# Moving the evacuation of the sorted column row from ScalarE to VectorE, with later waits for it on TensorE and ScalarE and a shifted row exponential

A Trainium2 kernel in raw Bass, reviewed for correctness before it was run.

## The reference

~~~python
import numpy as np
import jax
import jax.numpy as jnp
def _softmax(x, axis=-1):
    return jax.nn.softmax(x, axis=axis)
def _gelu(x):
    return jax.nn.gelu(x, approximate=True)
def _silu(x):
    return jax.nn.silu(x)
def _sigmoid(x):
    return jax.nn.sigmoid(x)
def _layernorm(x, axis=-1, eps=1e-05):
    m = jnp.mean(x, axis=axis, keepdims=True)
    v = jnp.var(x, axis=axis, keepdims=True)
    return (x - m) / jnp.sqrt(v + eps)
def _scatter_add(tgt, idx, src, axis=0):
    return tgt.at[idx].add(src)
def _segment_sum(src, seg, n):
    return jax.ops.segment_sum(src, seg, n)
kernel_name = 'mk_adj_resnorm_d1_adj_r2_5f6a17'
def setup_inputs(seed: int=0):
    np.random.seed(seed)
    _w = jnp.asarray
    def _rec_inputs():
        import jax
        import jax.numpy as jnp
        _gk = jax.random.key(seed)
        x = -9.806e-05 + 1 * jax.random.normal(jax.random.fold_in(_gk, 1), (2048, 128), jnp.float32)
        _a = jax.random.bernoulli(jax.random.fold_in(_gk, 2), 0.00195312, (2048, 2048))
        _a = jnp.logical_or(_a, jnp.swapaxes(_a, -1, -2))
        _a = jnp.logical_or(_a, jnp.eye(2048, dtype=bool))
        _af = _a.astype(jnp.float32)
        _af = _af * jax.random.uniform(jax.random.fold_in(_gk, 3), (2048, 2048), jnp.float32, 0.05, 1)
        adj = _af
        return (x, adj)
    x, adj = _rec_inputs()
    def _L0_gnn_setup():
        import jax, jax.numpy as jnp
        import numpy as np
        N_NODE = 2048
        N_FEA_IN = 128
        N_FEA_OUT = 128
        key = jax.random.key(seed)
        k_x, k_a, k_w, k_att = jax.random.split(key, 4)
        stdv_w = 1.0 / np.sqrt(N_FEA_OUT)
        stdv_a = 1.0 / np.sqrt(2 * N_FEA_OUT)
        X = jax.random.normal(k_x, (N_NODE, N_FEA_IN), dtype=jnp.float32)
        A = jax.random.uniform(k_a, (N_NODE, N_NODE), dtype=jnp.float32)
        W = jax.random.uniform(k_w, (N_FEA_IN, N_FEA_OUT), minval=-stdv_w, maxval=stdv_w, dtype=jnp.float32)
        a = jax.random.uniform(k_att, (1, 2 * N_FEA_OUT), minval=-stdv_a, maxval=stdv_a, dtype=jnp.float32)
        return {'X': X, 'A': A, 'W': W, 'a': a}
    _L0_gnn_all = _L0_gnn_setup()
    _L0_gnn_in = {k: v for k, v in _L0_gnn_all.items() if k in ('W', 'a')}
    del _L0_gnn_all
    return {'x': x, 'adj': adj, 'L0_gnn_W': _L0_gnn_in['W'], 'L0_gnn_a': _L0_gnn_in['a']}
def reference(x, adj, L0_gnn_W, L0_gnn_a):
    import jax
    import jax.numpy as jnp
    def _L0_gnn_ref(X, A, W, a):
        import jax, jax.numpy as jnp
        import numpy as np
        N_NODE = 2048
        N_FEA_IN = 128
        N_FEA_OUT = 128
        XW = jnp.matmul(X, W)
        f = W.shape[1]
        s_col = jnp.matmul(XW, a[0, :f])
        s_row = jnp.matmul(XW, a[0, f:])
        Z1 = jax.nn.leaky_relu(s_row[:, None] + s_col[None, :], negative_slope=0.01)
        den = jnp.exp(Z1)
        num = jnp.matmul(A, den)
        att = jnp.where(num != 0, den / jnp.where(num != 0, num, 1.0), 0.0)
        H = jnp.matmul(A, jnp.matmul(att, XW))
        return H
    x = _layernorm(x + _L0_gnn_ref(x, adj, L0_gnn_W, L0_gnn_a), axis=-1)
    return x
_drawn_inputs = setup_inputs
def setup_inputs(seed=0):
    import zlib
    import numpy as np
    out = dict(_drawn_inputs(seed))
    spreads = {}
    factors = {}
    for name, (base, spread) in spreads.items():
        noise = np.random.default_rng([zlib.crc32(name.encode()), seed]).standard_normal(out[name].shape)
        drawn = base * np.exp(spread * noise) if base else spread * noise
        out[name] = jnp.asarray(drawn.astype(out[name].dtype))
    for name, factor in factors.items():
        out[name] = (out[name] * factor).astype(out[name].dtype)
    return out
~~~

## The kernel before

This version passed the check below.

Parts that the change does not touch are left out, as marked.

~~~python
import concourse.bass as bass
from concourse import mybir
from contextlib import ExitStack
import numpy as np
P = 128
W = 512
FEAT = 128
SLOPE = 0.01
EPS = 1e-5
NONE = 30000.0
TINY = 1e-18
NODES = 2048
NB = NODES // P
NS = 2 * NB - 1
BATCH = ((0, 8), (8, 16), (16, 20), (20, 24), (24, 28), (28, NS))
EARLY = 3
LOGS_AT = {2: 3, 5: 4, 9: 5}
EXPS_AT = {3: 3, 6: 4, 10: 5}
LOWS_AT = {3: 3, 7: 4, 11: 5}
WEIGHTS_AT = {1: 1, 4: 2, 8: 3}
CROW = 9
AHEAD = 6
IDLE_FROM = 11
OWN_CASTS = 1
CAST_AT = ((1,), (2,), (3,), (4, 5), (6,), (7, 8), (9,), (10, 11), (12,), (13,), (14,), (15,))
ACT_CASTS = (5, 8, 11)
LRING = 3
RING = 5
OWN = 10
AHOT = 9
LAG = 2
XG = 4
SUMS_AT = ((), (0,), (1,), (2,), (3,), (4,), (5, 6), (7,), (8, 9), (10,), (11, 12), (13,), (14,), (15,), (), ())
HALVED = NB - 1
LAST = 2 * NB + NB - HALVED
ITEMS = ([(t // NB, t % NB, 0, 2) for t in range(NB + HALVED)]
         + [(1, J, c, 1) for c in range(2) for J in range(HALVED, NB)])
FULL = NB + HALVED
PARTS = ((0, 4), (4, 4), (8, 4), (12, 2), (14, 1), (15, 1))
R = 128
R2 = 96
SUMROWS = 7 * NB
DSCALE = 8 * float(np.log(2.0))
# ... lines 44 to 52 left out
def graph_attention_layernorm(nc, xT, x, adjT, w, wT, a2, cst, before, ids, out):
# ... lines 54 to 58 left out
    ALU = mybir.AluOpType
    ACT = mybir.ActivationFunctionType
    AX = mybir.AxisListType
    N = NODES
    NC = N // W
    H = N // 2
    NG = 3
    ctx = ExitStack()
    with ctx:
        def sb(name, shape, dt=F32):
            return ctx.enter_context(nc.sbuf_tensor(name, shape, dt))
        def sem(name):
            return ctx.enter_context(nc.semaphore(name))
        def dram(name, shape, dt=F32):
            return nc.dram_tensor(name, shape, dt, kind="Internal").ap()
        A = sb("A", [P, 2, NB, 2, H], F16)
        stage = sb("stage", [P, NG * H])
        rrow = sb("rrow", [P, N])
        crow = sb("crow", [P, N])
        D = sb("D", [P, 2, NS, P], F16)
        xws = sb("xws", [P, N])
# ... lines 80 to 83 left out
        E = sb("E", [P, NB, R], F16)
# ... lines 85 to 157 left out
        BT = rrow
        Bn = crow[:, :].bitcast(F16).rearrange("p (b d f) -> p b d f", b=NB, d=2)
        B16 = D[:, :, :, :].rearrange("p a s j -> p (a s j)")[:, 0:2 * N].rearrange("p (b d f) -> p b d f", b=NB, d=2)
        xs = stage[:, 0:N]
        y = crow[:, :].rearrange("p (b f) -> p b f", b=NB)
        d_xw = dram("d_xw", [N, FEAT])
        d_b = dram("d_b", [N, 2 * FEAT], F16)
        def of_block(b):
            return (b // 3, b % 3 * (FEAT + 1)) if b < 12 else (5 + (b - 12) // 2, b % 2 * (FEAT + 1))
        ps = ctx.enter_context(nc.psum_tensor("ps", [P, 8, W], F32))
        num = [ps[:, c, :] for c in range(NC)]
        num2 = [ps[:, 2 * i:2 * i + 2, :].rearrange("p c w -> p (c w)") for i in range(2)]
        sum_bank = [2, 3, 6, 7]
        by_column = [ps[:, b, 0:4 * SUMROWS].rearrange("p (i b g) -> p i b g", i=4, b=NB) for b in (6, 7)]
        turned = crow[:, 0:8 * SUMROWS].rearrange("p (c i g b) -> p c i g b", c=2, i=4, g=7)
        bt = [ps[:, NC + c, :] for c in range(NC)]
        names = """b_late warm_sb p_rst rst_sb slot_hot p_slot in_w in_x0 in_x1 in_x2 in_x3 in_ws in_c p_wa wa_sb p_row p_col r_even r_odd rcol_sb ccol_sb p_xw xw_sb xw_out
            const ramp flags flags_used flags_sum own vals_r vals_c pv where low_places far hots_act hots_c tot tot_sb upto cmp_lohi p_lohi cmp_slots p_slots hots p_place perm_r perm_c rs_ready cs_ready thr hot p_pre top p_top rowtop cmax crow_t crow_sb
            slots_ready mask_ready hi_done hi_late hi_dve lo_dve e_zero e_hi e_ready p_sums sums_hi sums_sb
            m_ready e_exp v d_z d_exp d_lo bias_ready w_exp w_hi w_lo num_ready
# ... lines 178 to 180 left out
        S = {n: sem(n) for n in names}
# ... lines 182 to 192 left out
        def num_of(t):
            return num2[t % 2] if t < FULL else num[half_bank(t)]
        def read_before(t):
            if t < FULL:
                return t - 1
            i = t - FULL
            return FULL - 1 + i // 2 if i < 4 else FULL + i - 3
        def in_halves(t):
            return NB <= t < FULL - 2
        def wide(t):
            return W * ITEMS[t][3]
        def batch(i):
            s0, s1 = BATCH[i]
            z = zlate[:, 0:(s1 - s0) * P] if i >= 2 else tmp[:, i * H:(i + 1) * H]
            return (z, [D[:, d, s0:s1, :].rearrange("p s j -> p (s j)") for d in range(2)], s1)
        @block.sync
# ... lines 209 to 232 left out
        def _(pool):
# ... lines 234 to 254 left out
            def values(i, col, n, done):
                nc.gpsimd.tensor_scalar(vals[:, i, :, 0:2], idt[:, :, :], 1.0 if i else 2.0, None, ALU.mult).then_inc(S["pv"], 1)
                nc.gpsimd.tensor_copy(vals[:, i, :, 2], col[:, :]).then_inc(S["pv"], 1)
                pool.wait_ge(S["pv"], n + 2)
# ... lines 259 to 292 left out
            for b in range(NB):
                if b % 4 == 0 and b != 4:
                    pool.wait_ge(S["b_lo"], max(b // 4, 1))
                nc.gpsimd.indirect_dma_start(
                    out=d_b, out_offset=bass.IndirectOffsetOnAxis(ap=ranku[:, b:b + 1], axis=0),
                    in_=Bn[:, b, :, :].rearrange("p d f -> p (d f)"), in_offset=None).then_inc(S["b_out" if b < NB - 2 else "b_late"], 16)
        def h_block(b):
            if b == NB - 1:
                return ps[:, 0, 0:2 * P]
            return ps[:, b // 2, b % 2 * 2 * P:(b % 2 + 1) * 2 * P]
        def h_sums(b0, n, d):
            if n == 1:
                return h_block(b0)[:, d * P:(d + 1) * P]
            return ps[:, b0 // 2:(b0 + n) // 2, :].rearrange("p c (i d f) -> p (c i) d f", i=2, d=2)[:, :, d, :]
        @block.tensor
        def _(pe):
            def keep_warm(count, bank):
                for _ in range(count):
                    nc.tensor.matmul(ps[:, bank, :], sums[:, 0:P], sums[:, 0:W], start=True, stop=True)
            pe.wait_ge(S["warm_sb"], 1)
            keep_warm(4, 5)
            pe.wait_ge(S["in_w"], 32)
            nc.tensor.matmul(bt[0][:, 0:2], wTs[:, :], a2s[:, :], start=True, stop=True).then_inc(S["p_wa"], 1)
            keep_warm(5, 5)
            pe.wait_ge(S["wa_sb"], 1)
            pe.wait_ge(S["const"], 4)
# ... lines 319 to 321 left out
            def columns_of_r():
                for b in range(NB):
                    if b % 4 == 0:
                        h, c = divmod(b // 4, 2)
                        pe.wait_ge(S["r_odd"] if c else S["r_even"], h + 1)
                    mm = nc.tensor.transpose(bt[3][:, 32 * b:32 * b + 32], rrow[0:32, b * P:(b + 1) * P], ident[0:32, 0:32])
                mm.then_inc(S["p_col"], 1)
            def rows_of_xw_c(b):
                bank, o = of_block(b)
                return nc.tensor.matmul(ps[:, bank, o:o + FEAT + 1], xTs[:, b * P:(b + 1) * P], xw_c, start=True, stop=True)
            for c in range(NC):
                rows_of(c)
# ... lines 334 to 351 left out
            def place_sorted(i):
                for b in range(NB):
                    if i:
                        pe.wait_ge(S["hots_c"], 1 + b // (NB // 2))
                    elif b >= AHOT:
                        pe.wait_ge(S["hots_act"], b - AHOT + 1)
                        pe.wait_ge(S["hots"], AHOT)
                    else:
                        pe.wait_ge(S["hots"], b + 1)
                    mm = nc.tensor.matmul(bt[1][:, 0:5 * NB], lowhot[:, b, :], moved[:, b, :, :].rearrange("p v h -> p (v h)"),
# ... lines 362 to 376 left out
            mm.then_inc(S["tot"], 1)
            keep_warm(4, 2)
            pe.wait_ge(S["tot_sb"], 1)
            nc.tensor.matmul(num[1][0:NB, 64:65], tri[0:NB, 0:NB], total, start=True, stop=False)
            nc.tensor.matmul(num[1][0:NB, 64:65], ident[0:NB, 0:NB], total, start=False, stop=True).then_inc(S["upto"], 1)
            keep_warm(4, 2)
            pe.wait_ge(S["cmp_lohi"], 1)
            pe.wait_ge(S["rst_sb"], 1)
# ... lines 385 to 388 left out
            nc.tensor.matmul(num[3][:, 64:64 + NS], ones16[0:NB - 1, :], slot_flags, start=True, stop=True).then_inc(S["p_slots"], 1)
            keep_warm(4, 2)
            pe.wait_ge(S["cs_ready"], 1)
            for b in range(NB):
# ... lines 393 to 400 left out
            def add_sums(n):
                wait_lo(pe, n)
                for c in range(2):
                    bank = sum_bank[c]
                    nc.tensor.matmul(ps[0:R, bank, :], E[:, n, :], A[:, 0, n, 0, c * W:(c + 1) * W],
                                     start=(n == 0), stop=False, skip_group_check=True)
                    mm = nc.tensor.matmul(ps[0:R2, bank, :], E[:, n, 0:R2], A[:, 0, n, 1, c * W:(c + 1) * W],
                                          start=False, stop=(n == NB - 1), skip_group_check=True)
                if n == NB - 1:
                    mm.then_inc(S["p_sums"], 1)
            def add_column_sums(b):
                wait_lo(pe, NB + b)
                for i in range(8):
                    to = by_column[i // 4][:, i % 4, b, :]
                    nc.tensor.matmul(to, A[:, 1, b, 0, i * P:(i + 1) * P], E[:, b, b:b + 6 * NB + 1:NB],
                                     start=True, stop=False, skip_group_check=True)
                    mm = nc.tensor.matmul(to[:, 0:6], A[:, 1, b, 1, i * P:(i + 1) * P], E[:, b, b:b + 5 * NB + 1:NB],
                                          start=False, stop=True, skip_group_check=True)
                if b == NB - 1:
                    mm.then_inc(S["p_columns"], 1)
            def turn_sums():
                for c in range(2):
                    pe.wait_ge(S["turned"], 2)
                    for i in range(4):
                        mm = nc.tensor.transpose(ps[0:SUMROWS, 6 + c, i * P:(i + 1) * P], turned[:, c, i, :, :].rearrange("p g b -> p (g b)"),
                                                 ident[:, :])
                    mm.then_inc(S["p_sums2"], 1)
            for n in range(NB):
                add_sums(n)
                if n >= IDLE_FROM:
                    for _ in range(4):
                        nc.tensor.matmul(num[0], E[:, 0, :], A[:, 0, 0, 0, 0:W], start=True, stop=True)
            pe.wait_ge(S["crow_sb"], 1)
            pe.wait_ge(S["d_lo"], 2)
            HW = W // 2
            def add_num(t):
                h, J, c0, nc_ = ITEMS[t]
                bank = (2 * (t % 2) if t < FULL else half_bank(t)) - c0
                cols = range(c0, c0 + nc_)
                lo = pe.value_load(lohi[0:1, 0, J:J + 1], min_val=0, max_val=NB - 1)
                hi1 = pe.value_load(lohi[0:1, 1, J:J + 1], min_val=1, max_val=NB)
                if J == 0 and h:
                    pe.wait_ge(S["sums_sb"], 4)
                if h == 0 and J and J % 4 == 0:
                    pe.wait_ge(S["w_lo"], J // 4 + 1)
                if h == 0 and J % 4 == 1:
                    pe.wait_ge(S["d_lo"], 3 + J // 4)
                if t >= 2:
                    pe.wait_ge(S["num_read"], read_before(t))
                for c in cols:
                    o = h * H + c * W
                    if t == 0:
                        nc.tensor.matmul(num[bank + c], ident[0:1, 1:1 + P // 2].bitcast(F16), E[0:1, 0:4, :].rearrange("p b r -> p (b r)"),
                                         start=True, stop=False, skip_group_check=True)
                        continue
                    nc.tensor.matmul(num[bank + c][:, 0:HW], wgt[0:SUMROWS, J * P:(J + 1) * P], sums[0:SUMROWS, o:o + HW],
                                     start=True, stop=False, skip_group_check=True)
                with pe.Fori(lo, hi1) as k:
                    slot = J + (NB - 1) - k
                    for d, a in ((0, 0), (0, 1), (1, 0)):
                        for c in cols:
                            nc.tensor.matmul(num[bank + c], D[:, d, bass.ds(slot, 1), :], A[:, h, bass.ds(k, 1), a, c * W:(c + 1) * W],
                                             start=False, stop=False, skip_group_check=True)
                if t == 0:
# ... lines 465 to 467 left out
                        o = h * H + c * W
                        nc.tensor.matmul(num[bank + c][:, 0:HW], wgt[0:SUMROWS, J * P:(J + 1) * P], sums[0:SUMROWS, o:o + HW],
                                         start=False, stop=False, skip_group_check=True)
                for c in cols:
                    o = h * H + c * W + HW
                    mm = nc.tensor.matmul(num[bank + c][:, HW:W], wgt[0:SUMROWS, J * P:(J + 1) * P], sums[0:SUMROWS, o:o + HW],
                                          start=False, stop=True, skip_group_check=True)
                mm.then_inc(S["num_ready"], 1)
            def add_bt(t):
                h, J, c0, nc_ = ITEMS[t]
                if h == 0 and J % XG == 0:
                    pe.wait_ge(S[f"xws_in{J // XG}"], 16 * XG)
                if in_halves(t):
                    pe.wait_ge(S["att_lo"], t - NB + 1)
                    pe.wait_ge(S["xw_lo"], 2)
                    for c in range(c0, c0 + nc_):
                        for i, (d, a) in enumerate(((0, 0), (1, 0), (0, 1))):
                            mm = nc.tensor.matmul(bt[2 * h + c], xw16[:, d, J, :], att16[t % 2][:, a, (c - c0) * W:(c - c0 + 1) * W],
                                                  start=(J == 0 and i == 0), stop=False)
                        mm.then_inc(S["bt_added"], 1)
                    return
                pe.wait_ge(S["att_ready"], t + 1)
                for c in range(c0, c0 + nc_):
                    nc.tensor.matmul(bt[2 * h + c], xws[:, J * FEAT:(J + 1) * FEAT], L_t[t % LRING][:, (c - c0) * W:(c - c0 + 1) * W],
                                     start=(J == 0), stop=(J == NB - 1)).then_inc(S["bt_added"], 1)
            def transpose_b(c, to):
                for b in range(4 * c, 4 * c + 4):
                    mm = nc.tensor.transpose(ps[:, to, (b % 4) * P:(b % 4 + 1) * P], BT[:, b * P:(b + 1) * P], ident[:, :])
                return mm
            for t in range(LAST):
                add_num(t)
                if t < NB:
                    for b in SUMS_AT[t]:
                        add_column_sums(b)
                if t == NB - 2:
                    turn_sums()
                if t >= LAG:
                    add_bt(t - LAG)
                if t == NB + LAG + 2:
                    pe.wait_ge(S["bt0_sb"], 1)
                    transpose_b(0, NC)
                    transpose_b(1, NC + 1).then_inc(S["b_t0"], 1)
            add_bt(LAST - 2)
            pe.wait_ge(S["b_lo"], 1)
            pe.wait_ge(S["bt_sb"], 1)
            transpose_b(2, NC).then_inc(S["b_t"], 1)
            add_bt(LAST - 1)
            pe.wait_ge(S["bt3_sb"], 1)
            transpose_b(3, NC + 1).then_inc(S["b_t"], 1)
            pe.wait_ge(S["b_out"], 16 * (NB - 2))
            keep_warm(14, 2)
            firsts = (*range(0, NB, 2), NB - 1)
            lasts = (*range(1, NB, 2), NB - 2)
            def add_h(i, k):
                c, o = i // 4, i % 4 * P
                if i == NB - 1:
                    to = h_block(i)[:, 0:P]
                    if k == 0:
                        nc.tensor.matmul(to, ident[:, :], xs[:, i * P:(i + 1) * P], start=True, stop=False, skip_group_check=True)
                    for d, a in ((0, 0), (1, 0), (0, 1)):
                        mm = nc.tensor.matmul(to, A[:, c // 2, k, a, c % 2 * W + o:c % 2 * W + o + P], B16[:, k, d, :],
                                              start=False, stop=(k == NB - 1 and a == 1), skip_group_check=True)
                    return mm
# ... lines 531 to 534 left out
            for b0, n in PARTS:
                for k0 in range(0, NB, 4 if b0 == 0 else NB):
                    if b0 == 0:
                        pe.wait_ge(S[f"b_in{k0 // 4}"], 16)
                    for i in range(b0, b0 + n):
                        if i == NB - 1:
                            pe.wait_ge(S["var"], 1)
                            pe.wait_ge(S["x_in"], 16)
                        for k in range(k0, k0 + (4 if b0 == 0 else NB)):
                            mm = add_h(i, k)
                mm.then_inc(S["h"], 1)
        @block.scalar
        def _(act):
            nc.scalar.preload_act_table_set("natural_log_exp_and_others")
            for c in (0, 2):
                act.wait_ge(S["p_row"], c + 1)
                nc.scalar.copy(rrow[:, c * W:(c + 1) * W], num[c]).then_inc(S["r_even"], 1)
            for b in range(OWN):
                act.wait_ge(S["flags"], b + 1)
# ... lines 554 to 557 left out
            act.wait_ge(S["ccol_sb"], 1)
            act.wait_ge(S["flags_sum"], OWN)
            for n, k, o, bank in ((4, 3, 0, 0), (2, 2, 12, 5)):
                nc.scalar.copy(stage[:, o * FEAT:(o + n * k) * FEAT].rearrange("p (c k f) -> p c k f", c=n, k=k),
                               ps[:, bank:bank + n, 0:k * (FEAT + 1)].rearrange("p c (k f) -> p c k f", k=k)[:, :, :, 0:FEAT]
                               ).then_inc(S["xw_sb"], 1)
            act.wait_ge(S["ramp"], 1)
            act.wait_ge(S["pv"], 2)
            act.wait_ge(S["low_places"], 1)
            for b in range(AHOT, NB):
                nc.scalar.activation(far[:, b - AHOT, :], ramp16[:, 0:P], ACT.Square, bias=place[:, 1, b:b + 1], scale=-1.0).then_inc(S["far"], 1)
            for b in range(AHOT, NB):
                act.wait_ge(S["far"], b - AHOT + 1)
                nc.scalar.activation(lowhot[:, b, :], far[:, b - AHOT, :], ACT.Relu, bias=onesr[:, 0:1], scale=-1.0).then_inc(S["hots_act"], 1)
            act.wait_ge(S["p_rst"], 1)
            act.wait_ge(S["tot"], 1)
            nc.scalar.copy(total, num[3][0:NB, 0:1]).then_inc(S["tot_sb"], 1)
            nc.scalar.mul(rst, num[0][0:NB, 0:P], 1.0 - SLOPE).then_inc(S["rst_sb"], 1)
            act.wait_ge(S["m_ready"], 1)
            nc.scalar.activation(eexp, rs[:, :], ACT.Exp, bias=sc[:, 0:1], scale=1.0 - SLOPE).then_inc(S["e_exp"], 1)
            nc.scalar.activation(ecol[:, :], rs[:, :], ACT.Exp, bias=sc[:, 1:2], scale=SLOPE).then_inc(S["e_exp"], 1)
            act.wait_ge(S["e_zero"], 4)
            Ef = E[:, :, :].rearrange("p b r -> p (b r)")
            for g in range(3):
                o = 32 * g
                nc.scalar.activation(Ef[:, o:o + (R + 1) * (NB - 1) + 1:R + 1], rs[:, :], ACT.Exp, bias=sc[:, 0:1],
                                     scale=1.0 - SLOPE).then_inc(S["e_hi"], 1)
            act.wait_ge(S["e_exp"], 2)
            def weights(g):
                if g:
                    act.wait_ge(S["d_lo"], g + 2)
                for j in range(4):
                    J = 4 * g + j
                    nc.scalar.activation(wx[g][:, j * P:(j + 1) * P], (crow if g else crow_ps)[:, J * P:(J + 1) * P], ACT.Exp, bias=wbias[:, J:J + 1],
                                         scale=cstt[:, 0:1]).then_inc(S["w_exp"], 1)
                act.wait_ge(S["w_exp"], 4 * (g + 1))
                nc.scalar.copy(wgt[:, g * W:(g + 1) * W], wx[g]).then_inc(S["w_hi"], 1)
            def high_part(n):
                act.wait_ge(S[f"g{n}"], 16)
                nc.scalar.activation(A[:, 0, n, 0, :], raw[n], ACT.Copy, scale=ecol[:, n:n + 1]).then_inc(S["hi_done"], 1)
            for n in range(CROW + 1):
                high_part(n)
            act.wait_ge(S["crow_t"], 1)
            crow_ps = ps[:, 4:8, :].rearrange("p c w -> p (c w)")
            act.wait_ge(S["slots_ready"], 1)
            def columns(s0, s1):
                return nc.values_load_multi_w_load_instructions(
                    jk[0:1, s0:s1], engines=[mybir.EngineType.Activation], min_val=0, max_val=(NB - 1) * P,
                    skip_runtime_bounds_check_because="a multiple of 128 below N")[1]
            jc = list(columns(0, BATCH[2][1]))
            def den_logs(i):
                z, _, s1 = batch(i)
                c_row = crow if i >= 2 else crow_ps
                if i > 2:
                    act.wait_ge(S["w_lo"], i - 1)
                for s in range(BATCH[i][0], s1):
                    o = (s - BATCH[i][0]) * P
                    nc.scalar.activation(z[:, o:o + P], c_row[:, bass.ds(jc[s], P)], ACT.Relu, bias=rslot[:, s:s + 1],
                                         scale=1.0 - SLOPE).then_inc(S["d_z"], 1)
            def den_exps(i):
                z, (hi16, _), s1 = batch(i)
                act.wait_ge(S["d_z"], s1)
                nc.scalar.activation(hi16, z, ACT.Exp, bias=sc[:, 5:6])
                nc.scalar.activation(z, z, ACT.Exp, bias=sc[:, 5:6]).then_inc(S["d_exp"], 1)
            act.wait_ge(S["cs_ready"], 1)
            nc.scalar.activation(cs[:, :], cs[:, :], ACT.Relu, bias=sc[:, 7:8]).then_inc(S["capped"], 1)
            act.wait_ge(S["capped"], 1)
            nc.scalar.activation(cfloor[:, :], cs[:, :], ACT.Exp, scale=SLOPE - 1.0).then_inc(S["floors"], 1)
            den_logs(0)
            for n in (CROW + 1, CROW + 2):
                high_part(n)
            den_logs(1)
            for n in range(CROW + 3, NB - OWN_CASTS):
                high_part(n)
            den_exps(0)
            den_exps(1)
            act.wait_ge(S["xw_out"], 16)
            act.wait_ge(S["mask_ready"], 1)
            weights(0)
            nc.scalar.copy(crow[:, :], crow_ps).then_inc(S["crow_sb"], 1)
            act.wait_ge(S["crow_sb"], 1)
            def split_sums(c):
                if c < 2:
                    act.wait_ge(S["p_sums"], 1)
                else:
                    act.wait_ge(S["p_sums2"], c - 1)
                nc.scalar.copy(sums[0:SUMROWS, c * W:(c + 1) * W], ps[0:SUMROWS, sum_bank[c], :]).then_inc(S["sums_hi"], 1)
            def exp_row(h):
                act.wait_ge(S["flags"], NB)
                nc.scalar.activation(rrow[:, h * H:(h + 1) * H], rrow[:, h * H:(h + 1) * H], ACT.Exp, bias=sc[:, 0:1],
                                     scale=1.0 - SLOPE).then_inc(S["er"], 1)
            for c in range(2):
                split_sums(c)
            den_logs(2)
            den_exps(2)
            exp_row(0)
            act.wait_ge(S["d_lo"], 2)
            act.wait_ge(S["bias_ready"], 1)
            act.wait_ge(S["w_lo"], 1)
            def b_out(c):
                act.wait_ge(S["b_t"], c - 1)
                nc.scalar.copy(Bn[:, 4 * c:4 * c + 4, 0, :], bt[c - 2].rearrange("p (b f) -> p b f", f=FEAT)).then_inc(S["b_sb"], 1)
            for t in range(LAST):
                J = ITEMS[t][1]
                L = L_t[t % LRING][:, 0:wide(t)]
                act.wait_ge(S["num_ready"], t + 1)
                if t >= LRING:
                    act.wait_ge(S["bt_added"], added_upto(t - LRING + 1))
                if t >= LRING and in_halves(t - LRING):
                    act.wait_ge(S["att_lo"], t - LRING - NB + 1)
                nc.scalar.activation(L, num_of(t), ACT.Square, scale=1.0 / 256).then_inc(S["sq_done"], 1)
                act.wait_ge(S["sq_done"], t + 1)
                nc.scalar.activation(L, L, ACT.Ln, bias=epst[:, 1:2]).then_inc(S["ln_done"], 1)
                if in_halves(t - 1):
                    act.wait_ge(S["att_ready"], t)
                    if t - 1 == NB:
                        act.wait_ge(S["p_columns"], 1)
                        act.wait_ge(S["lo_dve"], 2 * NB)
                    else:
                        act.wait_ge(S["bt_added"], added_upto(t - 2))
                    nc.scalar.copy(att16[(t - 1) % 2][:, 0, 0:W], L_t[(t - 1) % LRING][:, 0:W]).then_inc(S["att_hi"], 1)
                act.wait_ge(S["ln_done"], t + 1)
                nc.scalar.activation(L, L, ACT.Exp, bias=cs[:, J:J + 1], scale=-1.0).then_inc(S["exp_done"], 1)
                if 1 <= t <= len(CAST_AT) and CAST_AT[t - 1][-1] in ACT_CASTS:
                    b = CAST_AT[t - 1][-1]
                    act.wait_ge(S[f"g{b}"], 32)
                    wait_lo(act, NB + b - 1)
                    nc.scalar.activation(A[:, 1, b, 0, :], raw[NB + b], ACT.Copy, scale=ecol[:, b:b + 1]).then_inc(S["hi_late"], 1)
                if t == NB - 2:
                    for c in (2, 3):
                        split_sums(c)
                if t == NB - 3:
                    act.wait_ge(S["p_columns"], 1)
                    act.wait_ge(S["d_z"], NS)
                    act.wait_ge(S["w_exp"], NB)
                    for c in range(2):
                        nc.scalar.copy(turned[:, c, :, :, :], by_column[c].rearrange("p i b g -> p i g b")).then_inc(S["turned"], 1)
                if t == NB - 1:
                    exp_row(1)
                if t in (NB - 4, NB - 1):
                    g = int(t == NB - 1)
                    for i in range(2 * g, 2 * g + 2):
                        act.wait_ge(S[f"xws_in{i}"], 16 * XG)
                    nc.scalar.copy(xw16[:, 0, 8 * g:8 * g + 8, :], xws[:, g * H:(g + 1) * H].rearrange("p (b f) -> p b f", f=FEAT)
                                   ).then_inc(S["xw_hi"], 1)
                if t == NB + LAG:
                    act.wait_ge(S["bt_added"], 2 * NB)
                    nc.scalar.copy(BT[:, 0:H], ps[:, NC:NC + 2, :].rearrange("p c w -> p (c w)")).then_inc(S["bt0_sb"], 1)
                if t == NB + LAG + 3:
                    act.wait_ge(S["d_z"], NS)
                    act.wait_ge(S["w_exp"], NB)
                    act.wait_ge(S["b_t0"], 1)
                    nc.scalar.copy(Bn[:, 0:NB // 2, 0, :], ps[:, NC:NC + 2, :].rearrange("p c (b f) -> p (c b) f", f=FEAT)).then_inc(S["b0_sb"], 1)
                if t == 0:
                    jc.extend(columns(BATCH[2][1], NS))
                if t in WEIGHTS_AT:
                    weights(WEIGHTS_AT[t])
                if t in LOGS_AT:
                    den_logs(LOGS_AT[t])
                if t in EXPS_AT:
                    den_exps(EXPS_AT[t])
            b_out(2)
            act.wait_ge(S["bt_added"], 4 * NB)
            nc.scalar.copy(BT[:, 3 * W:N], bt[3]).then_inc(S["bt3_sb"], 1)
            b_out(3)
            for i, (b, n) in enumerate(PARTS):
                act.wait_ge(S["var"], i + 1)
                nc.scalar.activation(rstd[:, b:b + n], mv[:, b:b + n, 1], ACT.Sqrt, bias=epst[:, 0:1]).then_inc(S["std"], 1)
        @block.vector
        def _(dve):
            chain = [0]
            def link(ins):
                chain[0] += 1
                ins.then_inc(S["v"], 1)
                dve.wait_ge(S["v"], chain[0])
            V = nc.vector
            V.memset(sums[:, 0:W], 0.0).then_inc(S["warm_sb"], 1)
            dve.wait_ge(S["p_wa"], 1)
            V.tensor_copy(wa[:, :, :], bt[0][:, 0:2].unsqueeze(2).to_broadcast([P, 2, P])).then_inc(S["wa_sb"], 1)
            for c in (1, 3):
                dve.wait_ge(S["p_row"], c + 1)
                V.tensor_copy(rrow[:, c * W:(c + 1) * W], num[c]).then_inc(S["r_odd"], 1)
            def rank_step(b):
                if b >= RING:
                    dve.wait_ge(S["flags_used"], b - RING + 1)
                    dve.wait_ge(S["flags_sum"], min(b - RING + 1, OWN))
# ... lines 744 to 756 left out
            def mark_places(i, at):
# ... lines 758 to 760 left out
                link(V.tensor_tensor(highhot, split[:, 0, :].unsqueeze(2).to_broadcast([P, NB, NB]),
                                     ramp16[:, 0:NB].unsqueeze(1).to_broadcast([P, NB, NB]), ALU.is_equal))
                dve.wait_ge(S["vals_c" if i else "vals_r"], 1)
                V.tensor_tensor(moved, highhot.unsqueeze(2).to_broadcast([P, NB, 5, NB]),
                                vals[:, i, :, :].unsqueeze(3).to_broadcast([P, NB, 5, NB]), ALU.mult)
# ... lines 766 to 774 left out
            def fetch_places(i, out_col, done, ready):
# ... lines 776 to 778 left out
                if i == 0:
                    with nc.allow_low_precision(reason="whole numbers below 2 ** 12"):
                        link(V.tensor_reduce(perm[:, 0, 0, :], number, AX.X, ALU.add))
                    V.tensor_scalar(perm[:, 0, 1, :], perm[:, 0, 0, :], 1.0, None, ALU.add).then_inc(S[done], 1)
                else:
                    with nc.allow_low_precision(reason="whole numbers below 2 ** 12"):
                        V.tensor_reduce(perm[:, 1, 2, :], number, AX.X, ALU.add).then_inc(S[done], 1)
# ... lines 786 to 793 left out
            for b in range(NB):
                rank_step(b)
                if b == 10:
                    dve.wait_ge(S["p_xw"], 1)
                    V.tensor_copy(ccol[:, 0:12].rearrange("p (c k) -> p c k", c=4), ps[:, 0:4, FEAT:3 * (FEAT + 1):FEAT + 1])
                    V.tensor_copy(ccol[:, 12:NB].rearrange("p (c k) -> p c k", c=2), ps[:, 5:7, FEAT:2 * (FEAT + 1):FEAT + 1]
                                  ).then_inc(S["ccol_sb"], 1)
                if b == 11:
# ... lines 802 to 876 left out
            def residual(n):
                if n < NB - OWN_CASTS:
                    dve.wait_ge(S["hi_done"], n + 1)
                elif n - NB in ACT_CASTS:
                    dve.wait_ge(S["hi_late"], ACT_CASTS.index(n - NB) + 1)
                else:
                    dve.wait_ge(S["hi_dve"], n - NB + OWN_CASTS + 1 - sum(b < n - NB for b in ACT_CASTS))
                low_part(V, n).then_inc(S["lo_dve"], 1)
            def high_part(n):
                h, b = divmod(n, NB)
                dve.wait_ge(S[f"g{b}"], 16 * (h + 1))
                if h:
                    wait_lo(dve, n - 1)
                V.tensor_scalar(A[:, h, b, 0, :], raw[n], ecol[:, b:b + 1], None, ALU.mult).then_inc(S["hi_dve"], 1)
            scales()
            fetch_places(1, cs, "perm_c", "cs_ready")
            staircase()
            staircase_slots()
            def weights_low(g):
                dve.wait_ge(S["w_hi"], g + 1)
                V.tensor_tensor(wgt[64:R2, g * W:(g + 1) * W], wx[g][64:R2, :], wgt[64:R2, g * W:(g + 1) * W], ALU.subtract
                                ).then_inc(S["w_lo"], 1)
            residual(0)
            residual(1)
            slot_values()
            for n in range(2, NB - OWN_CASTS):
                residual(n)
            den_halves(0)
            for n in range(NB - OWN_CASTS, NB):
                high_part(n)
                residual(n)
            den_halves(1)
            weights_low(0)
            dve.wait_ge(S["floors"], 1)
            V.tensor_scalar(cs[:, :], cs[:, :], sc[:, 3:4], 1.0 - SLOPE, ALU.subtract, ALU.mult).then_inc(S["bias_ready"], 1)
            def split_sums(c):
                dve.wait_ge(S["sums_hi"], c + 1)
                V.tensor_tensor(sums[32:64, c * W:(c + 1) * W], ps[32:64, sum_bank[c], :], sums[32:64, c * W:(c + 1) * W],
                                ALU.subtract).then_inc(S["sums_sb"], 1)
            for c in range(2):
                split_sums(c)
            den_halves(2)
            high_part(NB + 0)
            residual(NB)
            def b_low(c):
                dve.wait_ge(S["b_sb"], c - 1)
                V.tensor_tensor(Bn[:, 4 * c:4 * c + 4, 1, :], bt[c - 2].rearrange("p (b f) -> p b f", f=FEAT), Bn[:, 4 * c:4 * c + 4, 0, :],
                                ALU.subtract).then_inc(S["b_lo"], 1)
            def bt_back(c):
                dve.wait_ge(S["bt_added"], added_upto(FULL + (NB - HALVED) * (c - 1)))
                V.tensor_copy(BT[:, c * W:(c + 1) * W], bt[c]).then_inc(S["bt_sb"], 1)
            for t in range(LAST):
                h, J = ITEMS[t][0:2]
                L = L_t[t % LRING][:, 0:wide(t)]
                J = ITEMS[t][1]
                o = h * H + ITEMS[t][2] * W
                if in_halves(t - 1):
                    dve.wait_ge(S["att_hi"], t - NB)
                    dve.wait_ge(S["att_hi2"], t - NB)
                    V.tensor_tensor(att16[(t - 1) % 2][:, 1, :], L_t[(t - 1) % LRING], att16[(t - 1) % 2][:, 0, :], ALU.subtract
                                    ).then_inc(S["att_lo"], 1)
                if t in (NB - 3, NB):
                    g = int(t == NB)
                    dve.wait_ge(S["xw_hi"], g + 1)
                    V.tensor_tensor(xw16[:, 1, 8 * g:8 * g + 8, :], xws[:, g * H:(g + 1) * H].rearrange("p (b f) -> p b f", f=FEAT),
                                    xw16[:, 0, 8 * g:8 * g + 8, :], ALU.subtract).then_inc(S["xw_lo"], 1)
                if t - 1 in WEIGHTS_AT:
                    weights_low(WEIGHTS_AT[t - 1])
                if 1 <= t <= len(CAST_AT) and CAST_AT[t - 1][-1] not in ACT_CASTS:
                    residual(NB + CAST_AT[t - 1][-1])
                if t == LAST - 1:
                    bt_back(2)
                dve.wait_ge(S["exp_done"], t + 1)
# ... lines 950 to 965 left out
                if t == NB + LAG + 3:
                    dve.wait_ge(S["b0_sb"], 1)
                    V.tensor_tensor(Bn[:, 0:NB // 2, 1, :], ps[:, NC:NC + 2, :].rearrange("p c (b f) -> p (c b) f", f=FEAT),
                                    Bn[:, 0:NB // 2, 0, :], ALU.subtract).then_inc(S["b_lo"], 1)
                if t in LOWS_AT:
# ... lines 971 to 984 left out
            for p, (b0, n) in enumerate(PARTS):
                dve.wait_ge(S["h"], p + 1)
                blocks = range(b0, b0 + n)
                if b0 == NB - 1:
                    rows = [h_block(b0)[:, 0:P]]
                else:
                    rows = [y[:, b, :] for b in blocks]
                    link(V.tensor_tensor(y[:, b0:b0 + n, :], xs[:, b0 * P:(b0 + n) * P].rearrange("p (b f) -> p b f", f=FEAT),
# ... lines 993 to 1005 left out
def kernel(x, adj, L0_gnn_W, L0_gnn_a):
# ... lines 1007 to 1022 left out
    args = [nc.dram_tensor(n, v.shape, mybir.dt.from_np(v.dtype), kind="ExternalInput").ap() for n, v in arrays.items()]
    args.append(nc.dram_tensor("out", x.shape, mybir.dt.float32, kind="ExternalOutput").ap())
# ... lines 1025 to 1028 left out
~~~

## The change

The change takes the 2048-column copy of the sorted column row out of ScalarE's critical path before the main loop and gives it to VectorE, in two halves counted by `crow_sb`. ScalarE's third batch of density logs reads the row straight from PSUM, so it need not wait for the copy. TensorE starts the first numerator item without the copy and waits for it only before banks 4 to 7 are reused. The first half of the row exponential moves behind item 0's activations, and ten warming matmuls fill TensorE's gap after item 0.

~~~diff
--- before.py
+++ after.py
@@ -429,9 +429,8 @@
                 add_sums(n)
                 if n >= IDLE_FROM:
                     for _ in range(4):
                         nc.tensor.matmul(num[0], E[:, 0, :], A[:, 0, 0, 0, 0:W], start=True, stop=True)
-            pe.wait_ge(S["crow_sb"], 1)
             pe.wait_ge(S["d_lo"], 2)
             HW = W // 2
             def add_num(t):
                 h, J, c0, nc_ = ITEMS[t]
@@ -495,8 +494,12 @@
                     mm = nc.tensor.transpose(ps[:, to, (b % 4) * P:(b % 4 + 1) * P], BT[:, b * P:(b + 1) * P], ident[:, :])
                 return mm
             for t in range(LAST):
                 add_num(t)
+                if t == 0:
+                    keep_warm(10, 2)
+                if t == 1:
+                    pe.wait_ge(S["crow_sb"], 2)
                 if t < NB:
                     for b in SUMS_AT[t]:
                         add_column_sums(b)
                 if t == NB - 2:
@@ -585,8 +588,9 @@
             act.wait_ge(S["e_exp"], 2)
             def weights(g):
                 if g:
                     act.wait_ge(S["d_lo"], g + 2)
+                    act.wait_ge(S["crow_sb"], 2)
                 for j in range(4):
                     J = 4 * g + j
                     nc.scalar.activation(wx[g][:, j * P:(j + 1) * P], (crow if g else crow_ps)[:, J * P:(J + 1) * P], ACT.Exp, bias=wbias[:, J:J + 1],
                                          scale=cstt[:, 0:1]).then_inc(S["w_exp"], 1)
@@ -606,11 +610,12 @@
                     skip_runtime_bounds_check_because="a multiple of 128 below N")[1]
             jc = list(columns(0, BATCH[2][1]))
             def den_logs(i):
                 z, _, s1 = batch(i)
-                c_row = crow if i >= 2 else crow_ps
+                c_row = crow if i > 2 else crow_ps
                 if i > 2:
                     act.wait_ge(S["w_lo"], i - 1)
+                    act.wait_ge(S["crow_sb"], 2)
                 for s in range(BATCH[i][0], s1):
                     o = (s - BATCH[i][0]) * P
                     nc.scalar.activation(z[:, o:o + P], c_row[:, bass.ds(jc[s], P)], ACT.Relu, bias=rslot[:, s:s + 1],
                                          scale=1.0 - SLOPE).then_inc(S["d_z"], 1)
@@ -633,10 +638,8 @@
             den_exps(1)
             act.wait_ge(S["xw_out"], 16)
             act.wait_ge(S["mask_ready"], 1)
             weights(0)
-            nc.scalar.copy(crow[:, :], crow_ps).then_inc(S["crow_sb"], 1)
-            act.wait_ge(S["crow_sb"], 1)
             def split_sums(c):
                 if c < 2:
                     act.wait_ge(S["p_sums"], 1)
                 else:
@@ -649,9 +652,8 @@
             for c in range(2):
                 split_sums(c)
             den_logs(2)
             den_exps(2)
-            exp_row(0)
             act.wait_ge(S["d_lo"], 2)
             act.wait_ge(S["bias_ready"], 1)
             act.wait_ge(S["w_lo"], 1)
             def b_out(c):
@@ -708,8 +710,9 @@
                     act.wait_ge(S["w_exp"], NB)
                     act.wait_ge(S["b_t0"], 1)
                     nc.scalar.copy(Bn[:, 0:NB // 2, 0, :], ps[:, NC:NC + 2, :].rearrange("p c (b f) -> p (c b) f", f=FEAT)).then_inc(S["b0_sb"], 1)
                 if t == 0:
+                    exp_row(0)
                     jc.extend(columns(BATCH[2][1], NS))
                 if t in WEIGHTS_AT:
                     weights(WEIGHTS_AT[t])
                 if t in LOGS_AT:
@@ -914,8 +917,10 @@
                 V.tensor_tensor(sums[32:64, c * W:(c + 1) * W], ps[32:64, sum_bank[c], :], sums[32:64, c * W:(c + 1) * W],
                                 ALU.subtract).then_inc(S["sums_sb"], 1)
             for c in range(2):
                 split_sums(c)
+            for c in range(2):
+                V.tensor_copy(crow[:, c * H:(c + 1) * H], ps[:, 4 + 2 * c:6 + 2 * c, :].rearrange("p c w -> p (c w)")).then_inc(S["crow_sb"], 1)
             den_halves(2)
             high_part(NB + 0)
             residual(NB)
             def b_low(c):
~~~

## The check

The check is the build for the chip, then a run in the instruction-level simulator with its race detector on. The run must end, and the outputs must be finite and agree with the reference within bounds. The ways it can end:

A. it passes
B. a data race: two accesses to the same memory (SBUF, PSUM or DRAM) that nothing orders, a PSUM bank conflict among them
C. a semaphore race: a wait that different increments can meet, or an increment or clear that is not ordered with a wait and can change what the wait sees
D. deadlock or hang: instructions wait on each other for ever, whether the build finds the cycle, the simulator stops, or the run times out
E. NaN or inf turns up in an output or on the way
F. wrong values: finite, but they differ from the reference by more than the check allows
G. a read of memory that was never written or still holds another tile's data, or an access out of bounds
H. the build refuses the kernel: no space, an operand or instruction that the hardware rules do not allow, or a check of the builder such as low-precision accumulation
I. the chip stops the program with an error

## The review, before the run

**PSUM banks 4–7 (`crow_ps`), the riskiest place.** The transposes before `crow_t` write them. Their readers are now ScalarE (`den_logs(0..2)`, `weights(0)`) and VectorE (`V.tensor_copy(crow[:, c * H:(c + 1) * H], ps[:, 4 + 2 * c:6 + 2 * c, :]...)`).
- Write before read is ordered. VectorE passes `sums_hi` >= 2, which ScalarE raises after `crow_t`.
- `den_logs(0)`, `den_logs(1)` and `weights(0)` precede ScalarE's `split_sums`, so `sums_hi` orders them before the copy.
- `den_logs(2)` is not ordered. It follows `split_sums(1)` on ScalarE and, through `c_row = crow if i > 2 else crow_ps`, reads four 128-column pieces of banks 4–7. VectorE starts its copy after its own `split_sums(1)`, which needs only `sums_hi` >= 2. The next link between the engines is `den_halves(2)`, after the copy.

The two copies cover all four banks and all partitions, so whatever `jc[16..19]` holds, some VectorE read meets the same bank and quadrant. Both accesses are reads, so no data is overwritten. The Trainium skill's PSUM page still counts a ScalarE read against a VectorE read of one bank and quadrant as a collision.

Rough times from `sums_hi` = 1: ScalarE's second split ends near 0.57 µs and its four logs near 1.6–1.8 µs. VectorE's two splits end near 1.3 µs, then it reads banks 4–5 for about 1.2 µs and banks 6–7 after that. Real overlap depends on `jc`, but no semaphore forbids it. The old code ran all these reads on ScalarE. Elsewhere the kernel orders such pairs: ScalarE waits for `ccol_sb` before reading the banks VectorE reads for `ccol`.

**Reuse of banks 4–7 by TensorE.** `SUMS_AT[0]` is empty and `add_bt` starts at t = 2, so the first new write is `add_column_sums(0)` at t = 1. `add_num(1)` waits `d_lo` >= 3, which follows `den_exps(2)` and so `den_logs(2)`. `crow_sb` >= 2 covers the copy. Safe.

**`crow` in SBUF.** VectorE writes it. ScalarE reads it in `weights(1..3)` and `den_logs(3..5)`, each behind `act.wait_ge(S["crow_sb"], 2)`. `turned`, `Bn` and `y` reuse it later, after those reads. Safe.

**`crow_sb` counts.** Two increments from one engine, and all visible waits ask for 2. No increment depends on a TensorE instruction that waits for it.

**Warming matmuls.** `keep_warm(10, 2)` writes bank 2, last read by both engines' `split_sums(0)`. Item 0 uses `sums` columns 0–1023, so its elided lines should wait for `sums_sb` >= 2 and `w_lo` >= 1. The initial memset fills rows 112–127 of columns 0–511, and later splits write other columns. `add_num(1)` reopens bank 2 with `start=True`. Safe.

**Item 0 without the early wait.** It writes banks 0 and 1 and needs slots 0–15, covered by `d_lo` >= 2. Safe.

**`exp_row(0)`.** It runs after item 0's `Exp` and waits only for `flags`. Its consumer is not shown; the natural one is VectorE's work on item 0, which ScalarE does not wait for here. No cycle is visible.

**Shapes and numerics.** Each half copies [128, 1024] fp32 to [128, 1024] fp32. Values are unchanged.

The place that deserves the least trust is `den_logs(2)` on `crow_ps` beside VectorE's copies. The main doubt is whether the detector counts two reads of a bank as a conflict.

A 0.36, B 0.54, C 0.02, D 0.03, E 0.01, F 0.02, G 0.01, H 0.01, I 0.00
Forecast: B

## The result

The version failed with a data race.

~~~text
PsumBankConflict: PSUM bank conflict (core 0): DVE READ(ps) and the earlier Activation READ(ps) both use PSUM bank 6, partitions 0-31, and nothing orders them: the earlier instruction is Activation instruction #83 and engine DVE is only synchronized with Activation instructions through #79. Two engines may not access one 2048-byte PSUM bank within the same 32-partition quadrant at the same time, reads included and whether or not their bytes overlap (here partitions 0-127 on Activation and 0-127 on DVE): the bank is one single-ported RAM per partition and the hardware does not arbitrate. On trn2 the NEFF runs to completion and NRT reports TRAINIUM_NC_ERROR_TYPE_PSUM_COLLISION (NRT_EXEC_COMPLETED_WITH_ERR, code 1004), a colliding read can return corrupted data and a colliding Activation or DVE write is mostly dropped; measured for every pairing of a PE write, an Activation read or write and a DVE read or write in one block, clean across quadrants and across banks. Order the two with a semaphore wait, or put them on different banks. (neuron-cc's scheduler fences such pairs, in a pass concourse does not run; Tile serializes the accesses to each PSUM bank.)
Prior Instruction I-4665 : ACT Activation out=[dt.float32@zlate_set+384:[[512, 128], [1, 128]]] in=[dt.float32@ps_set:R[Activation_tmp_4663][[4096, 128], [1, 128]], dt.float32@rslot_set+19:[[31, 128], [1, 1]], 0.99, 0] func=ActivationFunctionType.Relu  update:S[d_z]++1
Current Instruction I-5350 : DVE TensorCopy out=[dt.float32@crow_set+1024:[[2048, 128], [1, 1024]]] in=[dt.float32@ps_set+3072:[[4096, 128], [1, 1024]]]  update:S[crow_sb]++1
~~~

## The repair

A later version passed the same check. Against the failing version:

~~~diff
--- before.py
+++ after.py
@@ -912,18 +912,19 @@
             weights_low(0)
             dve.wait_ge(S["floors"], 1)
             V.tensor_scalar(cs[:, :], cs[:, :], sc[:, 3:4], 1.0 - SLOPE, ALU.subtract, ALU.mult).then_inc(S["bias_ready"], 1)
             def split_sums(c):
                 dve.wait_ge(S["sums_hi"], c + 1)
                 V.tensor_tensor(sums[32:64, c * W:(c + 1) * W], ps[32:64, sum_bank[c], :], sums[32:64, c * W:(c + 1) * W],
                                 ALU.subtract).then_inc(S["sums_sb"], 1)
             for c in range(2):
                 split_sums(c)
+            dve.wait_ge(S["d_z"], BATCH[2][1])
             for c in range(2):
                 V.tensor_copy(crow[:, c * H:(c + 1) * H], ps[:, 4 + 2 * c:6 + 2 * c, :].rearrange("p c w -> p (c w)")).then_inc(S["crow_sb"], 1)
             den_halves(2)
             high_part(NB + 0)
             residual(NB)
             def b_low(c):
                 dve.wait_ge(S["b_sb"], c - 1)
                 V.tensor_tensor(Bn[:, 4 * c:4 * c + 4, 1, :], bt[c - 2].rearrange("p (b f) -> p b f", f=FEAT), Bn[:, 4 * c:4 * c + 4, 0, :],
                                 ALU.subtract).then_inc(S["b_lo"], 1)
~~~

## Why

The fault is an unordered pair of PSUM reads. The change moves the evacuation of banks 4 to 7 from ScalarE to VectorE: `V.tensor_copy(crow[:, c * H:(c + 1) * H], ps[:, 4 + 2 * c:6 + 2 * c, :].rearrange("p c w -> p (c w)")).then_inc(S["crow_sb"], 1)`. It also changes `c_row = crow if i >= 2 else crow_ps` to `c_row = crow if i > 2 else crow_ps`. As a result `den_logs(2)` on ScalarE reads pieces of the same four banks directly. Before the change, ScalarE made every one of these reads in its own program order, and `den_logs(2)` read `crow` from SBUF.

The two sides of the message can be identified by arithmetic.
- **ScalarE:** the Relu writes `zlate_set+384` with bias `rslot_set+19`. Batch 2 is slots 16 to 19, and `o = (19 - 16) * 128 = 384`, so this is s = 19, the last log of `den_logs(2)`. Its input column comes from a register.
- **VectorE:** the copy reads `ps_set+3072` and writes `crow_set+1024`. Since 3072 / 512 = 6, this is the c = 1 trip, which covers banks 6 and 7.

The conflict is in bank 6, so `jc[19]` lay between 1024 and 1535. Both accesses cover partitions 0 to 127.

On ScalarE the code order is the two `split_sums` copies, each raising `sums_hi`, and then the four logs. VectorE's last wait before its copies is `dve.wait_ge(S["sums_hi"], c + 1)` with c = 1. That orders it after the second split copy and after nothing later. The message says VectorE is synchronized through Activation instruction #79 and that the conflicting one is #83. A gap of four fits the four logs exactly, if #79 is that second split copy. Earlier readers of the banks, `den_logs(0)`, `den_logs(1)` and `weights(0)`, precede `split_sums` and are therefore ordered.

The repair adds one line before the copies: `dve.wait_ge(S["d_z"], BATCH[2][1])`. Each log increments `d_z` by 1, and the batches hold 8, 8 and 4 slots. The value 20 is therefore reached only when s = 19 has completed. Only ScalarE's logs raise `d_z` in the code as printed, so no other increment shown can meet the wait early.

The line cannot close a cycle through `crow_sb`. `den_logs(2)` does not wait for that semaphore, because `act.wait_ge(S["crow_sb"], 2)` stands under `if i > 2:`. The wait orders the accesses themselves, so it cures the fault and does not merely quiet the checker. The repaired version passed.

The warming matmuls, the move of `exp_row(0)`, the later TensorE wait and the `crow_sb` waits in `weights` and `den_logs` have no part in this failure. The repair leaves them unchanged.

Another ordering would be to let batch 2 read `crow` again behind a wait for `crow_sb` of 2 (not run). It would put ScalarE back behind the copy.

The evidence does not settle why the c = 0 copy of banks 4 and 5 was not reported first. It may be that none of `jc[16..19]` pointed there. It also does not show whether the reads overlap in time on hardware.

## On a chip

Yes, if the two reads overlap in time: the Trainium skill, "PSUM — Partial Sum Buffer", measured ScalarE-read against VectorE-read of one bank and quadrant as raising `PSUM_COLLISION` (status 1004), with readers mostly getting wrong data, which here would enter `crow` or the batch-2 logs. Whether they overlap is not shown; by the review's rough times the reported pair would miss each other by about 0.7 to 0.9 µs, but no semaphore guarantees it.

## The review in hindsight

The review was right, and the deciding step was "`den_logs(2)` is not ordered." It listed the readers of the column row in banks 4 to 7 that the printed code shows after the move, then asked how far `sums_hi` >= 2 carries VectorE along ScalarE's program. It found the four logs just past that point. The message confirms this with #79 against #83.

It also did not let the register-held column hide the overlap. The two copies together cover all four banks, so some copy must meet each log's bank whatever `jc` holds.

It kept a large share for a pass over "whether the detector counts two reads of a bank as a conflict". The PSUM page it cited already includes reads against reads, and the tool applies the same rule.

Its times put the end of the logs near 1.6–1.8 µs and the read of banks 6–7 after about 2.5 µs. Those numbers would have cleared the pair that was reported. The forecast held because it rested on the missing semaphore and not on the times.

## What to carry to other kernels

When an evacuation of PSUM moves from one engine to another, list every remaining reader of those banks as well as the writers: program order on the old engine may have been the only thing separating them. A ScalarE read and a VectorE read of one bank and 32-partition quadrant need a semaphore between them, even though neither changes data. For a read whose column is in a register, assume it can land in any bank its range allows. Find the last increment the second engine has waited for, and treat what the first engine issues after it as unordered unless another chain of waits orders it.
